# A change to a kernel

A Trainium2 kernel in Tile. Each change is traced through the code before it is run; then its result is given, and at the end why.

## The kernel

This version passes the check below.

~~~python
from contextlib import ExitStack
import numpy as np
import concourse.bass as bass
import concourse.tile as tile
from concourse import mybir
from concourse._compat import with_exitstack
from concourse.masks import make_identity
F32 = mybir.dt.float32
U8 = mybir.dt.uint8
AF = mybir.ActivationFunctionType
ALU = mybir.AluOpType
AX = mybir.AxisListType
PSUM = bass.MemoryType.PSUM
P = 128
B, S, D, H, HD, DF = 32, 128, 256, 16, 16, 1024
KC = D // P
FC = DF // P
GB = 4
GT = GB * S
NG = B // GB
SCALE = HD ** -0.5
BIG = 3.0e38
@with_exitstack
def two_blocks(ctx: ExitStack, tc: tile.TileContext, a: dict, out: bass.AP):
    nc = tc.nc
    def pool(name, bufs, **kw):
        return ctx.enter_context(tc.tile_pool(name=name, bufs=bufs, **kw))
    const = pool("const", 1)
    dram = pool("dram", 1, space=bass.MemoryType.DRAM)
    ps_sc = pool("ps_sc", 2, space=PSUM)
    ps_pt = pool("ps_pt", 2, space=PSUM)
    ps_mm = pool("ps_mm", 2, space=PSUM)
    def mm(shape, name):
        return ps_mm.tile(shape, F32, tag="mm", name=name)
    ident = const.tile([P, P], F32, name="ident")
    make_identity(nc, ident)
    neg_half = const.tile([P, GB], F32, name="neg_half")
    nc.gpsimd.memset(neg_half, -0.5)
    def load_weight(name, rows, cols, eng):
        t = const.tile([P, rows // P, cols], F32, name=f"w_{name}")
        eng.dma_start(out=t, in_=a[name].rearrange("(c p) n -> p c n", p=P))
        return t
    def load_rows(name, src, n):
        t = const.tile([P, n], F32, name=f"r_{name}")
        nc.sync.dma_start(out=t, in_=src.partition_broadcast(P))
        return t
    def load_cols(name):
        v = a[name]
        n = v.shape[0] // P
        t = const.tile([P, n], F32, name=f"c_{name}")
        with nc.allow_non_contiguous_dma(reason="short bias vectors, once"):
            nc.sync.dma_start(out=t, in_=v.rearrange("(c p) -> p c", p=P))
        return t
    mods = {}
    gates = {}
    with tc.tile_pool(name="prep", bufs=1) as prep:
        cond = prep.tile([B, D], F32, name="cond")
        nc.sync.dma_start(out=cond, in_=a["cond_1024"])
        ada = prep.tile([P, KC, 6 * D], F32, name="ada")
        nc.sync.dma_start(out=ada, in_=a["L0_xcond_ada_w"].rearrange("(c p) n -> p c n", p=P))
        lnw = []
        for i in (1, 2, 3):
            t = prep.tile([P, KC, 2 * D], F32, name=f"lnw{i}")
            nc.scalar.dma_start(out=t, in_=a[f"L1_xcond_ln{i}_w"].rearrange("(c p) n -> p c n", p=P))
            lnw.append(t)
        ada_bc = load_cols("L0_xcond_ada_b")
        ln_bc = [load_cols(f"L1_xcond_ln{i}_b") for i in (1, 2, 3)]
        silu = prep.tile([B, D], F32, name="silu")
        nc.scalar.activation(silu, cond, AF.Silu)
        embT = {}
        for name, src in (("raw", cond), ("silu", silu)):
            ps = mm([P, KC, B], f"ps_emb_{name}")
            for c in range(KC):
                nc.tensor.transpose(ps[:, c, :], src[:, c * P:(c + 1) * P], ident[:B, :B])
            t = prep.tile([P, KC, B], F32, name=f"embT_{name}")
            nc.vector.tensor_copy(t, ps)
            embT[name] = t
        def modulation(name, w, emb, bias, col, one):
            ps = mm([P, KC, B], f"ps_mod_{name}")
            t = const.tile([P, KC, B], F32, name=f"mod_{name}")
            for c in range(KC):
                at = col + c * P
                for k in range(KC):
                    nc.tensor.matmul(
                        ps[:, c, :], lhsT=w[:, k, at:at + P], rhs=embT[emb][:, k, :],
                        start=(k == 0), stop=(k == KC - 1),
                    )
            for c in range(KC):
                b = bias[:, col // P + c:col // P + c + 1]
                nc.vector.tensor_scalar(t[:, c, :], ps[:, c, :], b, 1.0 if one else 0.0, ALU.add, ALU.add)
            return t
        for name, at in (("sa", 0), ("ff", 3)):
            mods["L0", name] = (
                modulation(f"{name}_scale", ada, "silu", ada_bc, (at + 1) * D, True),
                modulation(f"{name}_shift", ada, "silu", ada_bc, at * D, False),
            )
        for i in (1, 2, 3):
            mods["L1", i] = (
                modulation(f"ln{i}_gamma", lnw[i - 1], "raw", ln_bc[i - 1], 0, True),
                modulation(f"ln{i}_beta", lnw[i - 1], "raw", ln_bc[i - 1], D, False),
            )
        ada_b = a["L0_xcond_ada_b"]
        for name, at in (("sa", 2 * D), ("ff", 5 * D)):
            gbias = prep.tile([B, D], F32, name=f"gbias_{name}")
            nc.sync.dma_start(out=gbias, in_=ada_b[at:at + D].partition_broadcast(B))
            ps = mm([B, D], f"ps_gate_{name}")
            for k in range(KC):
                nc.tensor.matmul(ps, lhsT=embT["silu"][:, k, :], rhs=ada[:, k, at:at + D],
                                 start=(k == 0), stop=(k == KC - 1))
            t = prep.tile([B, D], F32, name=f"gate_{name}")
            nc.vector.tensor_tensor(t, ps, gbias, ALU.add)
            g = dram.tile([B, D], F32, name=f"gate_dram_{name}")
            nc.sync.dma_start(out=g, in_=t)
            gates[name] = g
        padded = {}
        raw = {}
        for name, cols in (("qkv_w", 3 * D), ("q_w", D), ("k_w", D)):
            if name == "qkv_w":
                w1 = const.tile([P, KC, D], F32, name="w_L1_v1")
                raw[name] = prep.tile([P, KC, 2 * D], F32, name="raw_qk")
                src = a["L1_xcond_qkv_w"].rearrange("(c p) n -> p c n", p=P)
                nc.scalar.dma_start(out=raw[name], in_=src[:, :, 0:2 * D])
                nc.scalar.dma_start(out=w1, in_=src[:, :, 2 * D:3 * D])
            else:
                raw[name] = prep.tile([P, KC, D], F32, name=f"raw_{name}")
                nc.scalar.dma_start(
                    out=raw[name], in_=a[f"L1_xcond_{name}"].rearrange("(c p) n -> p c n", p=P))
        for name, src, at in (("q1", "qkv_w", 0), ("k1", "qkv_w", D), ("q2", "q_w", 0), ("k2", "k_w", 0)):
            t = const.tile([P, KC, H, 2 * HD], F32, name=f"pad_{name}")
            for k in range(KC):
                w = raw[src][:, k, at:at + D].rearrange("p (h d) -> p h d", d=HD)
                nc.gpsimd.tensor_copy(t[:, k, :, 0:16], w)
                nc.gpsimd.tensor_copy(t[:, k, :, 16:24], w[:, :, 8:16])
                nc.gpsimd.tensor_copy(t[:, k, :, 24:32], w[:, :, 0:8])
            padded[name] = t.rearrange("p k h d -> p k (h d)")
    w_qkv = load_weight("L0_xcond_qkv_w", D, 3 * D, nc.sync)
    w_sa = load_weight("L0_xcond_sa_proj_w", D, D, nc.sync)
    w_q = load_weight("L0_xcond_q_w", D, D, nc.sync)
    w_kv = load_weight("L0_xcond_kv_w", D, 2 * D, nc.sync)
    w_ca = load_weight("L0_xcond_ca_proj_w", D, D, nc.sync)
    w_fc1 = load_weight("L0_xcond_fc1_w", D, DF, nc.sync)
    w_fc2 = load_weight("L0_xcond_fc2_w", DF, D, nc.sync)
    w1_sa = load_weight("L1_xcond_sa_out_w", D, D, nc.sync)
    w1_v2 = load_weight("L1_xcond_v_w", D, D, nc.sync)
    w1_ca = load_weight("L1_xcond_ca_out_w", D, D, nc.sync)
    w1_f1 = load_weight("L1_xcond_ffn_w1", D, DF, nc.sync)
    w1_f2 = load_weight("L1_xcond_ffn_w2", DF, D, nc.sync)
    c_qkv = load_cols("L0_xcond_qkv_b")
    c_q = load_cols("L0_xcond_q_b")
    c_kv = load_cols("L0_xcond_kv_b")
    c_fc1 = load_cols("L0_xcond_fc1_b")
    c_f1 = load_cols("L1_xcond_ffn_b1")
    r_v = load_rows("v", a["L0_xcond_qkv_b"][2 * D:3 * D], D)
    r_sa = load_rows("sa", a["L0_xcond_sa_proj_b"], D)
    r_vc = load_rows("vc", a["L0_xcond_kv_b"][D:2 * D], D)
    r_ca = load_rows("ca", a["L0_xcond_ca_proj_b"], D)
    r_fc2 = load_rows("fc2", a["L0_xcond_fc2_b"], D)
    r_f2 = load_rows("f2", a["L1_xcond_ffn_b2"], D)
    rope = const.tile([P, S], F32, name="rope")
    nc.sync.dma_start(out=rope, in_=a["rope"])
    fold = const.tile([P, P], F32, name="fold")
    nc.sync.dma_start(out=fold, in_=a["fold"])
    parity = const.tile([P, 2], F32, name="parity")
    nc.sync.dma_start(out=parity, in_=a["parity"])
    p_in = pool("p_in", 2)
    p_x = pool("p_x", 4)
    p_t = pool("p_t", 2)
    p_1 = pool("p_1", 1)
    p_p = pool("p_p", 3)
    p_s = pool("p_s", 4)
    def bcast(v, n):
        return v.unsqueeze(1).to_broadcast([P, n, v.shape[1]])
    def normed_T(x, eps, mod, g, name):
        mv = p_s.tile([P, GB, 2], F32, tag="mv", name=f"mv_{name}")
        for b in range(GB):
            st = p_s.tile([P, 6], F32, tag="st", name=f"st_{name}_{b}")
            nc.vector.bn_stats(st, x[:, b, :])
            nc.vector.bn_aggr(mv[:, b, :], st)
        ve = p_s.tile([P, GB], F32, tag="ve", name=f"ve_{name}")
        nc.gpsimd.tensor_scalar(ve, mv[:, :, 1], eps, None, ALU.add)
        rstd = p_s.tile([P, GB], F32, tag="rstd", name=f"rstd_{name}")
        nc.gpsimd.tensor_tensor(rstd, ve, neg_half, ALU.pow)
        xn = p_1.tile([P, GB, D], F32, tag="xn", name=f"xn_{name}")
        for b in range(GB):
            nc.vector.tensor_scalar(xn[:, b, :], x[:, b, :], mv[:, b, 0:1], rstd[:, b:b + 1],
                                    ALU.subtract, ALU.mult)
        xt = p_t.tile([P, KC, GT], F32, tag="xt", name=f"xt_{name}")
        for c in range(KC):
            ps = mm([P, GT], f"ps_xt_{name}_{c}")
            for b in range(GB):
                nc.tensor.transpose(ps[:, b * S:(b + 1) * S], xn[:, b, c * P:(c + 1) * P], ident)
            if mod is None:
                nc.vector.tensor_copy(xt[:, c, :], ps)
                continue
            scale, shift = mod
            for b in range(GB):
                at = g * GB + b
                cut = slice(b * S, (b + 1) * S)
                if b % 2:
                    nc.scalar.activation(xt[:, c, cut], ps[:, cut], AF.Identity,
                                         bias=shift[:, c, at:at + 1], scale=scale[:, c, at:at + 1])
                else:
                    nc.vector.tensor_scalar(xt[:, c, cut], ps[:, cut], scale[:, c, at:at + 1],
                                            shift[:, c, at:at + 1], ALU.mult, ALU.add)
        return xt
    def rows_T(w, col, src, name):
        ps = mm([P, GT], f"ps_{name}")
        for k in range(KC):
            nc.tensor.matmul(ps, lhsT=w[:, k, col:col + P], rhs=src[:, k, :],
                             start=(k == 0), stop=(k == KC - 1))
        return ps
    def values(w, col, src, bias, name):
        v = p_t.tile([P, GB, H, HD + 1], F32, tag="v", name=f"v_{name}")
        nc.gpsimd.memset(v[:, :, :, HD:HD + 1], 1.0)
        for b2 in range(0, GB, 2):
            ps = mm([P, 2, D], f"ps_v_{name}_{b2}")
            for b in range(2):
                for k in range(KC):
                    nc.tensor.matmul(ps[:, b, :], lhsT=src[:, k, (b2 + b) * S:(b2 + b + 1) * S],
                                     rhs=w[:, k, col:col + D], start=(k == 0), stop=(k == KC - 1))
            for b in range(2):
                to = v[:, b2 + b, :, 0:HD]
                frm = ps[:, b, :].rearrange("p (h d) -> p h d", d=HD)
                if bias is None:
                    nc.scalar.copy(to, frm)
                else:
                    nc.vector.tensor_tensor(to, frm, bias.rearrange("p (h d) -> p h d", d=HD), ALU.add)
        return v
    def plain_qk(wq, qcol, qsrc, qb, wk, kcol, ksrc, kb, name):
        q = p_t.tile([P, KC, GT], F32, tag="q", name=f"q_{name}")
        k = p_t.tile([P, KC, 2, GT], F32, tag="k", name=f"k_{name}")
        for c in range(KC):
            ps = rows_T(wq, qcol + c * P, qsrc, f"q_{name}_{c}")
            nc.scalar.activation(q[:, c, :], ps, AF.Identity, bias=qb[:, qcol // P + c:qcol // P + c + 1])
            ps = rows_T(wk, kcol + c * P, ksrc, f"k_{name}_{c}")
            for e in range(2):
                nc.vector.tensor_scalar(k[:, c, e, :], ps, kb[:, kcol // P + c:kcol // P + c + 1],
                                        parity[:, e:e + 1], ALU.add, ALU.mult)
        def scores(b, half):
            sc = ps_sc.tile([P, 2, 4 * S], F32, tag="sc", name=f"sc_{name}_{b}_{half}")
            cut = slice(b * S, (b + 1) * S)
            for c in range(KC):
                for r in range(2):
                    at = 32 * (2 * half + r)
                    nc.tensor.matmul(sc[:, r, c * 2 * S:(c + 1) * 2 * S], lhsT=q[at:at + 32, c, cut],
                                     rhs=k[at:at + 32, c, :, cut], start=True, stop=True)
            return sc, [c * 8 + (2 * half + r) * 2 + e for r in range(2) for c in range(2) for e in range(2)]
        return scores
    def rotary_qk(wq, qsrc, wk, ksrc, name):
        n = 2 * KC
        q = p_t.tile([P, n, GT], F32, tag="q", name=f"q_{name}")
        k = p_t.tile([P, n, GT], F32, tag="k", name=f"k_{name}")
        def turned(to, ps):
            nc.vector.tensor_tensor(to.rearrange("p (b s) -> p b s", s=S),
                                    ps.rearrange("p (b s) -> p b s", s=S), bcast(rope, GB), ALU.mult)
        for c in range(n):
            ps = rows_T(wk, c * P, ksrc, f"k_{name}_{c}")
            ku = p_1.tile([P, GT], F32, tag="ku", name=f"ku_{name}_{c}", bufs=2)
            turned(ku, ps)
            ps = rows_T(wq, c * P, qsrc, f"q_{name}_{c}")
            turned(q[:, c, :], ps)
            ps = mm([P, GT], f"ps_kf_{name}_{c}")
            nc.tensor.matmul(ps, lhsT=fold, rhs=ku, start=True, stop=True)
            nc.scalar.copy(k[:, c, :], ps)
        def scores(b, half):
            sc = ps_sc.tile([P, 2, 4 * S], F32, tag="sc", name=f"sc_{name}_{b}_{half}")
            cut = slice(b * S, (b + 1) * S)
            for c in range(n):
                for r in range(2):
                    at = 32 * (2 * half + r)
                    nc.tensor.matmul(sc[:, r, c * S:(c + 1) * S], lhsT=q[at:at + 32, c, cut],
                                     rhs=k[at:at + 32, c, cut], start=True, stop=True)
            return sc, [c * 4 + 2 * half + r for r in range(2) for c in range(n)]
        return scores
    def attention(scores, v, maskb, name):
        ot = p_1.tile([P, KC, GT], F32, tag="ot", name=f"ot_{name}")
        for b in range(GB):
            av = mm([P, H, HD + 1], f"av_{name}_{b}")
            for half in range(2):
                sc, heads = scores(b, half)
                sc = sc.rearrange("p r (j s) -> p (r j) s", s=S)
                n = len(heads)
                p = p_p.tile([P, n, S], F32, tag="p", name=f"p_{name}_{b}_{half}")
                frm = sc
                if maskb is not None:
                    nc.vector.tensor_tensor(p, sc, bcast(maskb[:, b, :], n), ALU.add)
                    frm = p
                top = p_s.tile([P, n], F32, tag="top", name=f"top_{name}_{b}_{half}")
                nc.vector.tensor_reduce(top, frm, AX.X, ALU.max)
                nc.vector.tensor_tensor(p, frm, top.unsqueeze(2).to_broadcast([P, n, S]), ALU.subtract)
                nc.scalar.activation(p, p, AF.Exp, scale=SCALE)
                for j0 in range(0, n, 4):
                    ps = ps_pt.tile([P, 4, S], F32, tag="pt", name=f"pt_{name}_{b}_{half}_{j0}")
                    for j in range(4):
                        nc.tensor.transpose(ps[:, j, :], p[:, j0 + j, :], ident)
                    pt = p_p.tile([P, 4, S], F32, tag="ptS", name=f"ptS_{name}_{b}_{half}_{j0}")
                    nc.scalar.copy(pt, ps)
                    for j in range(4):
                        h = heads[j0 + j]
                        nc.tensor.matmul(av[:, h, :], lhsT=pt[:, j, :], rhs=v[:, b, h, :],
                                         start=True, stop=True)
            rs = p_s.tile([P, H, 1], F32, tag="rs", name=f"rs_{name}_{b}")
            nc.vector.reciprocal(rs, av[:, :, HD:HD + 1])
            o = p_1.tile([P, H, HD], F32, tag="o", name=f"o_{name}_{b}", bufs=2)
            nc.vector.tensor_tensor(o, av[:, :, 0:HD], rs.to_broadcast([P, H, HD]), ALU.mult)
            of = o.rearrange("p h d -> p (h d)")
            ps = mm([P, KC, S], f"ps_ot_{name}_{b}")
            for c in range(KC):
                nc.tensor.transpose(ps[:, c, :], of[:, c * P:(c + 1) * P], ident)
            nc.scalar.copy(ot[:, :, b * S:(b + 1) * S], ps)
        return [ot[:, c, :] for c in range(KC)]
    def project(x, lhs, n, w, bias, gate, name):
        if bias is not None:
            for b in range(GB):
                if gate is None:
                    nc.gpsimd.tensor_tensor(x[:, b, :], x[:, b, :], bias, ALU.add)
                else:
                    gb = p_1.tile([P, D], F32, tag="gb", name=f"gb_{name}_{b}")
                    nc.gpsimd.tensor_tensor(gb, gate[:, b, :], bias, ALU.mult)
                    nc.gpsimd.tensor_tensor(x[:, b, :], x[:, b, :], gb, ALU.add)
        y = p_x.tile([P, GB, D], F32, tag="x", name=f"x_{name}")
        for b2 in range(0, GB, 2):
            ps = mm([P, 2, D], f"ps_{name}_{b2}")
            for b in range(2):
                for k in range(n):
                    nc.tensor.matmul(ps[:, b, :], lhsT=lhs[k][:, (b2 + b) * S:(b2 + b + 1) * S],
                                     rhs=w[:, k, :], start=(k == 0), stop=(k == n - 1))
            cut = slice(b2, b2 + 2)
            if gate is None:
                nc.vector.tensor_tensor(y[:, cut, :], ps, x[:, cut, :], ALU.add)
            else:
                t = p_1.tile([P, 2, D], F32, tag="gt", name=f"gt_{name}_{b2}")
                nc.vector.tensor_tensor(t, ps, gate[:, cut, :], ALU.mult)
                nc.gpsimd.tensor_tensor(y[:, cut, :], t, x[:, cut, :], ALU.add)
        return y
    def feed_forward(x, xt, w1, b1, w2, b2, gate, name):
        ht = []
        for tag in ("q", "k"):
            t = p_t.tile([P, FC // 2, GT], F32, tag=tag, name=f"ht_{tag}_{name}")
            ht += [t[:, f, :] for f in range(FC // 2)]
        for f in range(FC):
            ps = rows_T(w1, f * P, xt, f"h_{name}_{f}")
            nc.scalar.activation(ht[f], ps, AF.Gelu, bias=b1[:, f:f + 1])
        return project(x, ht, FC, w2, b2, gate, name)
    def load_gate(which, g):
        t = p_1.tile([P, GB, D], F32, tag="gate", name=f"gate_{which}_{g}")
        nc.sync.dma_start(out=t, in_=gates[which][g * GB:(g + 1) * GB, :].partition_broadcast(P))
        return t
    for g in range(NG):
        bs = slice(g * GB, (g + 1) * GB)
        x = p_x.tile([P, GB, D], F32, tag="x", name=f"xin_{g}")
        nc.sync.dma_start(out=x, in_=a["x"][bs].rearrange("b s d -> s b d"))
        cx = p_1.tile([P, GB, D], F32, tag="cx", name=f"cx_{g}")
        nc.sync.dma_start(out=cx, in_=a["ctx_1024"][bs].rearrange("b s d -> s b d"))
        m8 = p_in.tile([P, GB, S], U8, tag="m8", name=f"m8_{g}")
        nc.sync.dma_start(out=m8, in_=a["mask_BxS2_bf0"][bs, :].partition_broadcast(P))
        maskb = p_1.tile([P, GB, S], F32, tag="maskb", name=f"maskb_{g}")
        nc.vector.tensor_scalar(maskb, m8, -BIG, BIG, ALU.mult, ALU.mult)
        gate_sa = load_gate("sa", g)
        gate_ff = load_gate("ff", g)
        cxt = p_t.tile([P, KC, GT], F32, tag="cxt", name=f"cxt_{g}")
        for c in range(KC):
            ps = mm([P, GT], f"ps_cxt_{g}_{c}")
            for b in range(GB):
                nc.tensor.transpose(ps[:, b * S:(b + 1) * S], cx[:, b, c * P:(c + 1) * P], ident)
            nc.vector.tensor_copy(cxt[:, c, :], ps)
        n = f"a{g}"
        xt = normed_T(x, 1e-6, mods["L0", "sa"], g, n)
        scores = plain_qk(w_qkv, 0, xt, c_qkv, w_qkv, D, xt, c_qkv, n)
        v = values(w_qkv, 2 * D, xt, r_v, n)
        x = project(x, attention(scores, v, None, n), KC, w_sa, r_sa, gate_sa, n)
        n = f"b{g}"
        xt = normed_T(x, 1e-6, None, g, n)
        scores = plain_qk(w_q, 0, xt, c_q, w_kv, 0, cxt, c_kv, n)
        v = values(w_kv, D, cxt, r_vc, n)
        x = project(x, attention(scores, v, maskb, n), KC, w_ca, r_ca, None, n)
        n = f"c{g}"
        xt = normed_T(x, 1e-6, mods["L0", "ff"], g, n)
        x = feed_forward(x, xt, w_fc1, c_fc1, w_fc2, r_fc2, gate_ff, n)
        n = f"d{g}"
        xt = normed_T(x, 1e-5, mods["L1", 1], g, n)
        scores = rotary_qk(padded["q1"], xt, padded["k1"], xt, n)
        v = values(w1, 0, xt, None, n)
        x = project(x, attention(scores, v, None, n), KC, w1_sa, None, None, n)
        n = f"e{g}"
        xt = normed_T(x, 1e-5, mods["L1", 2], g, n)
        scores = rotary_qk(padded["q2"], xt, padded["k2"], cxt, n)
        v = values(w1_v2, 0, cxt, None, n)
        x = project(x, attention(scores, v, None, n), KC, w1_ca, None, None, n)
        n = f"f{g}"
        xt = normed_T(x, 1e-5, mods["L1", 3], g, n)
        x = feed_forward(x, xt, w1_f1, c_f1, w1_f2, r_f2, None, n)
        nc.sync.dma_start(out=out[bs].rearrange("b s d -> s b d"), in_=x)
_TRANSPOSED = [f"L1_xcond_{n}" for n in (
    "ln1_w", "ln2_w", "ln3_w", "qkv_w", "sa_out_w", "q_w", "k_w", "v_w", "ca_out_w", "ffn_w1", "ffn_w2")]
def _constants():
    row = np.arange(P)
    half = HD // 2
    inv = 1.0 / np.float32(10000.0) ** (np.arange(half, dtype=np.float32) / np.float32(half))
    ang = np.arange(S, dtype=np.float32)[None, :] * inv[row % half][:, None].astype(np.float32)
    sign = np.where(row % HD < half, -1.0, 1.0)[:, None]
    rope = np.where((row % 32 < HD)[:, None], np.cos(ang), sign * np.sin(ang))
    fold = (row[:, None] // 32 == row[None, :] // 32) & (row[:, None] % HD == row[None, :] % HD)
    parity = np.stack([row // HD % 2 == 0, row // HD % 2 == 1], 1)
    return {k: np.ascontiguousarray(v, np.float32) for k, v in (("rope", rope), ("fold", fold), ("parity", parity))}
def kernel(**inputs):
    import concourse.bacc as bacc
    from concourse.bass_utils import run_bass_kernel_spmd
    nc = bacc.Bacc("TRN2", target_bir_lowering=False, num_devices=1)
    arrays, args = {}, {}
    for name, v in {**inputs, **_constants()}.items():
        v = np.asarray(v)
        if name in _TRANSPOSED:
            v = v.T
        if v.dtype == np.bool_:
            v = v.view(np.uint8)
        v = np.ascontiguousarray(v)
        arrays[f"in_{name}"] = v
        args[name] = nc.dram_tensor(f"in_{name}", v.shape, mybir.dt.from_np(v.dtype), kind="ExternalInput").ap()
    out = nc.dram_tensor("out", (B, S, D), F32, kind="ExternalOutput").ap()
    with tile.TileContext(nc) as tc:
        two_blocks(tc, args, out)
    r = run_bass_kernel_spmd(nc, [arrays], core_ids=[0])
    return r.results[0]["out"]
~~~

## The check

Each version is built for the chip and then run in the instruction-level simulator with its race detector on. The run must end, and the outputs must be finite and agree with the reference within bounds. A version can fail by a data race, a semaphore race, a deadlock, NaN or inf, wrong values, a read of memory that it has not written, or a refusal by the build. The simulator fills memory that was never written with NaN and refuses most reads of bytes that still belong to an earlier tile. Tile gives a tile its slot at its first write; tiles of one tag take their slots in the order in which the code first writes them, while other ready work may be reordered; a deadlock over slots is found when the kernel is built.

## Change 1, to the kernel above

~~~diff
--- before.py
+++ after.py
@@ -20,6 +20,11 @@
 NG = B // GB
 SCALE = HD ** -0.5
 BIG = 3.0e38
+LEAD = 24
+class Stream:
+    def __init__(self, pool, i):
+        self.one = pool(f"one{i}", 1)
+        self.x = pool(f"x{i}", 2)
 @with_exitstack
 def two_blocks(ctx: ExitStack, tc: tile.TileContext, a: dict, out: bass.AP):
     nc = tc.nc
@@ -162,15 +167,12 @@
     nc.sync.dma_start(out=fold, in_=a["fold"])
     parity = const.tile([P, 2], F32, name="parity")
     nc.sync.dma_start(out=parity, in_=a["parity"])
-    p_in = pool("p_in", 2)
-    p_x = pool("p_x", 4)
-    p_t = pool("p_t", 2)
-    p_1 = pool("p_1", 1)
     p_p = pool("p_p", 3)
     p_s = pool("p_s", 4)
+    streams = [Stream(pool, i) for i in range(2)]
     def bcast(v, n):
         return v.unsqueeze(1).to_broadcast([P, n, v.shape[1]])
-    def normed_T(x, eps, mod, g, name):
+    def normed_T(wm, x, eps, mod, g, name):
         mv = p_s.tile([P, GB, 2], F32, tag="mv", name=f"mv_{name}")
         for b in range(GB):
             st = p_s.tile([P, 6], F32, tag="st", name=f"st_{name}_{b}")
@@ -180,11 +182,12 @@
         nc.gpsimd.tensor_scalar(ve, mv[:, :, 1], eps, None, ALU.add)
         rstd = p_s.tile([P, GB], F32, tag="rstd", name=f"rstd_{name}")
         nc.gpsimd.tensor_tensor(rstd, ve, neg_half, ALU.pow)
-        xn = p_1.tile([P, GB, D], F32, tag="xn", name=f"xn_{name}")
+        xn = wm.one.tile([P, GB, D], F32, tag="y", name=f"xn_{name}")
         for b in range(GB):
             nc.vector.tensor_scalar(xn[:, b, :], x[:, b, :], mv[:, b, 0:1], rstd[:, b:b + 1],
                                     ALU.subtract, ALU.mult)
-        xt = p_t.tile([P, KC, GT], F32, tag="xt", name=f"xt_{name}")
+        yield
+        xt = wm.one.tile([P, KC, GT], F32, tag="xt", name=f"xt_{name}")
         for c in range(KC):
             ps = mm([P, GT], f"ps_xt_{name}_{c}")
             for b in range(GB):
@@ -202,6 +205,7 @@
                 else:
                     nc.vector.tensor_scalar(xt[:, c, cut], ps[:, cut], scale[:, c, at:at + 1],
                                             shift[:, c, at:at + 1], ALU.mult, ALU.add)
+            yield
         return xt
     def rows_T(w, col, src, name):
         ps = mm([P, GT], f"ps_{name}")
@@ -209,8 +213,8 @@
             nc.tensor.matmul(ps, lhsT=w[:, k, col:col + P], rhs=src[:, k, :],
                              start=(k == 0), stop=(k == KC - 1))
         return ps
-    def values(w, col, src, bias, name):
-        v = p_t.tile([P, GB, H, HD + 1], F32, tag="v", name=f"v_{name}")
+    def values(wm, w, col, src, bias, name):
+        v = wm.one.tile([P, GB, H, HD + 1], F32, tag="v", name=f"v_{name}")
         nc.gpsimd.memset(v[:, :, :, HD:HD + 1], 1.0)
         for b2 in range(0, GB, 2):
             ps = mm([P, 2, D], f"ps_v_{name}_{b2}")
@@ -225,10 +229,11 @@
                     nc.scalar.copy(to, frm)
                 else:
                     nc.vector.tensor_tensor(to, frm, bias.rearrange("p (h d) -> p h d", d=HD), ALU.add)
+            yield
         return v
-    def plain_qk(wq, qcol, qsrc, qb, wk, kcol, ksrc, kb, name):
-        q = p_t.tile([P, KC, GT], F32, tag="q", name=f"q_{name}")
-        k = p_t.tile([P, KC, 2, GT], F32, tag="k", name=f"k_{name}")
+    def plain_qk(wm, wq, qcol, qsrc, qb, wk, kcol, ksrc, kb, name):
+        q = wm.one.tile([P, KC, GT], F32, tag="q", name=f"q_{name}")
+        k = wm.one.tile([P, KC, 2, GT], F32, tag="k", name=f"k_{name}")
         for c in range(KC):
             ps = rows_T(wq, qcol + c * P, qsrc, f"q_{name}_{c}")
             nc.scalar.activation(q[:, c, :], ps, AF.Identity, bias=qb[:, qcol // P + c:qcol // P + c + 1])
@@ -236,6 +241,7 @@
             for e in range(2):
                 nc.vector.tensor_scalar(k[:, c, e, :], ps, kb[:, kcol // P + c:kcol // P + c + 1],
                                         parity[:, e:e + 1], ALU.add, ALU.mult)
+            yield
         def scores(b, half):
             sc = ps_sc.tile([P, 2, 4 * S], F32, tag="sc", name=f"sc_{name}_{b}_{half}")
             cut = slice(b * S, (b + 1) * S)
@@ -246,22 +252,23 @@
                                      rhs=k[at:at + 32, c, :, cut], start=True, stop=True)
             return sc, [c * 8 + (2 * half + r) * 2 + e for r in range(2) for c in range(2) for e in range(2)]
         return scores
-    def rotary_qk(wq, qsrc, wk, ksrc, name):
+    def rotary_qk(wm, wq, qsrc, wk, ksrc, name):
         n = 2 * KC
-        q = p_t.tile([P, n, GT], F32, tag="q", name=f"q_{name}")
-        k = p_t.tile([P, n, GT], F32, tag="k", name=f"k_{name}")
+        q = wm.one.tile([P, n, GT], F32, tag="q", name=f"q_{name}")
+        k = wm.one.tile([P, n, GT], F32, tag="k", name=f"k_{name}")
         def turned(to, ps):
             nc.vector.tensor_tensor(to.rearrange("p (b s) -> p b s", s=S),
                                     ps.rearrange("p (b s) -> p b s", s=S), bcast(rope, GB), ALU.mult)
         for c in range(n):
             ps = rows_T(wk, c * P, ksrc, f"k_{name}_{c}")
-            ku = p_1.tile([P, GT], F32, tag="ku", name=f"ku_{name}_{c}", bufs=2)
+            ku = wm.one.tile([P, GT], F32, tag="z", name=f"ku_{name}_{c}", bufs=2)
             turned(ku, ps)
             ps = rows_T(wq, c * P, qsrc, f"q_{name}_{c}")
             turned(q[:, c, :], ps)
             ps = mm([P, GT], f"ps_kf_{name}_{c}")
             nc.tensor.matmul(ps, lhsT=fold, rhs=ku, start=True, stop=True)
             nc.scalar.copy(k[:, c, :], ps)
+            yield
         def scores(b, half):
             sc = ps_sc.tile([P, 2, 4 * S], F32, tag="sc", name=f"sc_{name}_{b}_{half}")
             cut = slice(b * S, (b + 1) * S)
@@ -272,8 +279,8 @@
                                      rhs=k[at:at + 32, c, cut], start=True, stop=True)
             return sc, [c * 4 + 2 * half + r for r in range(2) for c in range(n)]
         return scores
-    def attention(scores, v, maskb, name):
-        ot = p_1.tile([P, KC, GT], F32, tag="ot", name=f"ot_{name}")
+    def attention(wm, scores, v, maskb, name):
+        ot = wm.one.tile([P, KC, GT], F32, tag="y", name=f"ot_{name}")
         for b in range(GB):
             av = mm([P, H, HD + 1], f"av_{name}_{b}")
             for half in range(2):
@@ -287,6 +294,8 @@
                     frm = p
                 top = p_s.tile([P, n], F32, tag="top", name=f"top_{name}_{b}_{half}")
                 nc.vector.tensor_reduce(top, frm, AX.X, ALU.max)
+                if maskb is not None:
+                    nc.vector.tensor_scalar(top, top, 2.0, 0.5, ALU.mult, ALU.mult)
                 nc.vector.tensor_tensor(p, frm, top.unsqueeze(2).to_broadcast([P, n, S]), ALU.subtract)
                 nc.scalar.activation(p, p, AF.Exp, scale=SCALE)
                 for j0 in range(0, n, 4):
@@ -301,24 +310,25 @@
                                          start=True, stop=True)
             rs = p_s.tile([P, H, 1], F32, tag="rs", name=f"rs_{name}_{b}")
             nc.vector.reciprocal(rs, av[:, :, HD:HD + 1])
-            o = p_1.tile([P, H, HD], F32, tag="o", name=f"o_{name}_{b}", bufs=2)
+            o = wm.one.tile([P, H, HD], F32, tag="o", name=f"o_{name}_{b}", bufs=2)
             nc.vector.tensor_tensor(o, av[:, :, 0:HD], rs.to_broadcast([P, H, HD]), ALU.mult)
             of = o.rearrange("p h d -> p (h d)")
             ps = mm([P, KC, S], f"ps_ot_{name}_{b}")
             for c in range(KC):
                 nc.tensor.transpose(ps[:, c, :], of[:, c * P:(c + 1) * P], ident)
             nc.scalar.copy(ot[:, :, b * S:(b + 1) * S], ps)
+            yield
         return [ot[:, c, :] for c in range(KC)]
-    def project(x, lhs, n, w, bias, gate, name):
+    def project(wm, x, lhs, n, w, bias, gate, name):
         if bias is not None:
             for b in range(GB):
                 if gate is None:
                     nc.gpsimd.tensor_tensor(x[:, b, :], x[:, b, :], bias, ALU.add)
                 else:
-                    gb = p_1.tile([P, D], F32, tag="gb", name=f"gb_{name}_{b}")
+                    gb = wm.one.tile([P, D], F32, tag="gb", name=f"gb_{name}_{b}")
                     nc.gpsimd.tensor_tensor(gb, gate[:, b, :], bias, ALU.mult)
                     nc.gpsimd.tensor_tensor(x[:, b, :], x[:, b, :], gb, ALU.add)
-        y = p_x.tile([P, GB, D], F32, tag="x", name=f"x_{name}")
+        y = wm.x.tile([P, GB, D], F32, tag="x", name=f"x_{name}")
         for b2 in range(0, GB, 2):
             ps = mm([P, 2, D], f"ps_{name}_{b2}")
             for b in range(2):
@@ -329,68 +339,86 @@
             if gate is None:
                 nc.vector.tensor_tensor(y[:, cut, :], ps, x[:, cut, :], ALU.add)
             else:
-                t = p_1.tile([P, 2, D], F32, tag="gt", name=f"gt_{name}_{b2}")
+                t = wm.one.tile([P, 2, D], F32, tag="z", name=f"gt_{name}_{b2}", bufs=2)
                 nc.vector.tensor_tensor(t, ps, gate[:, cut, :], ALU.mult)
                 nc.gpsimd.tensor_tensor(y[:, cut, :], t, x[:, cut, :], ALU.add)
+            yield
         return y
-    def feed_forward(x, xt, w1, b1, w2, b2, gate, name):
+    def feed_forward(wm, x, xt, w1, b1, w2, b2, gate, name):
         ht = []
         for tag in ("q", "k"):
-            t = p_t.tile([P, FC // 2, GT], F32, tag=tag, name=f"ht_{tag}_{name}")
+            t = wm.one.tile([P, FC // 2, GT], F32, tag=tag, name=f"ht_{tag}_{name}")
             ht += [t[:, f, :] for f in range(FC // 2)]
         for f in range(FC):
             ps = rows_T(w1, f * P, xt, f"h_{name}_{f}")
             nc.scalar.activation(ht[f], ps, AF.Gelu, bias=b1[:, f:f + 1])
-        return project(x, ht, FC, w2, b2, gate, name)
-    def load_gate(which, g):
-        t = p_1.tile([P, GB, D], F32, tag="gate", name=f"gate_{which}_{g}")
+            if f % 2:
+                yield
+        return (yield from project(wm, x, ht, FC, w2, b2, gate, name))
+    def load_gate(wm, which, g):
+        t = wm.one.tile([P, GB, D], F32, tag="gate", name=f"gate_{which}_{g}")
         nc.sync.dma_start(out=t, in_=gates[which][g * GB:(g + 1) * GB, :].partition_broadcast(P))
         return t
-    for g in range(NG):
+    def group(wm, g):
         bs = slice(g * GB, (g + 1) * GB)
-        x = p_x.tile([P, GB, D], F32, tag="x", name=f"xin_{g}")
+        x = wm.x.tile([P, GB, D], F32, tag="x", name=f"xin_{g}")
         nc.sync.dma_start(out=x, in_=a["x"][bs].rearrange("b s d -> s b d"))
-        cx = p_1.tile([P, GB, D], F32, tag="cx", name=f"cx_{g}")
+        cx = wm.one.tile([P, GB, D], F32, tag="y", name=f"cx_{g}")
         nc.sync.dma_start(out=cx, in_=a["ctx_1024"][bs].rearrange("b s d -> s b d"))
-        m8 = p_in.tile([P, GB, S], U8, tag="m8", name=f"m8_{g}")
+        m8 = wm.one.tile([P, GB, S], U8, tag="m8", name=f"m8_{g}")
         nc.sync.dma_start(out=m8, in_=a["mask_BxS2_bf0"][bs, :].partition_broadcast(P))
-        maskb = p_1.tile([P, GB, S], F32, tag="maskb", name=f"maskb_{g}")
-        nc.vector.tensor_scalar(maskb, m8, -BIG, BIG, ALU.mult, ALU.mult)
-        gate_sa = load_gate("sa", g)
-        gate_ff = load_gate("ff", g)
-        cxt = p_t.tile([P, KC, GT], F32, tag="cxt", name=f"cxt_{g}")
+        maskb = wm.one.tile([P, GB, S], F32, tag="maskb", name=f"maskb_{g}")
+        nc.vector.tensor_scalar(maskb, m8, -BIG, None, ALU.mult)
+        gate_sa = load_gate(wm, "sa", g)
+        cxt = wm.one.tile([P, KC, GT], F32, tag="cxt", name=f"cxt_{g}")
         for c in range(KC):
             ps = mm([P, GT], f"ps_cxt_{g}_{c}")
             for b in range(GB):
                 nc.tensor.transpose(ps[:, b * S:(b + 1) * S], cx[:, b, c * P:(c + 1) * P], ident)
             nc.vector.tensor_copy(cxt[:, c, :], ps)
+            yield
         n = f"a{g}"
-        xt = normed_T(x, 1e-6, mods["L0", "sa"], g, n)
-        scores = plain_qk(w_qkv, 0, xt, c_qkv, w_qkv, D, xt, c_qkv, n)
-        v = values(w_qkv, 2 * D, xt, r_v, n)
-        x = project(x, attention(scores, v, None, n), KC, w_sa, r_sa, gate_sa, n)
+        xt = yield from normed_T(wm, x, 1e-6, mods["L0", "sa"], g, n)
+        scores = yield from plain_qk(wm, w_qkv, 0, xt, c_qkv, w_qkv, D, xt, c_qkv, n)
+        v = yield from values(wm, w_qkv, 2 * D, xt, r_v, n)
+        o = yield from attention(wm, scores, v, None, n)
+        x = yield from project(wm, x, o, KC, w_sa, r_sa, gate_sa, n)
+        gate_ff = load_gate(wm, "ff", g)
         n = f"b{g}"
-        xt = normed_T(x, 1e-6, None, g, n)
-        scores = plain_qk(w_q, 0, xt, c_q, w_kv, 0, cxt, c_kv, n)
-        v = values(w_kv, D, cxt, r_vc, n)
-        x = project(x, attention(scores, v, maskb, n), KC, w_ca, r_ca, None, n)
+        xt = yield from normed_T(wm, x, 1e-6, None, g, n)
+        scores = yield from plain_qk(wm, w_q, 0, xt, c_q, w_kv, 0, cxt, c_kv, n)
+        v = yield from values(wm, w_kv, D, cxt, r_vc, n)
+        o = yield from attention(wm, scores, v, maskb, n)
+        x = yield from project(wm, x, o, KC, w_ca, r_ca, None, n)
         n = f"c{g}"
-        xt = normed_T(x, 1e-6, mods["L0", "ff"], g, n)
-        x = feed_forward(x, xt, w_fc1, c_fc1, w_fc2, r_fc2, gate_ff, n)
+        xt = yield from normed_T(wm, x, 1e-6, mods["L0", "ff"], g, n)
+        x = yield from feed_forward(wm, x, xt, w_fc1, c_fc1, w_fc2, r_fc2, gate_ff, n)
         n = f"d{g}"
-        xt = normed_T(x, 1e-5, mods["L1", 1], g, n)
-        scores = rotary_qk(padded["q1"], xt, padded["k1"], xt, n)
-        v = values(w1, 0, xt, None, n)
-        x = project(x, attention(scores, v, None, n), KC, w1_sa, None, None, n)
+        xt = yield from normed_T(wm, x, 1e-5, mods["L1", 1], g, n)
+        scores = yield from rotary_qk(wm, padded["q1"], xt, padded["k1"], xt, n)
+        v = yield from values(wm, w1, 0, xt, None, n)
+        o = yield from attention(wm, scores, v, None, n)
+        x = yield from project(wm, x, o, KC, w1_sa, None, None, n)
         n = f"e{g}"
-        xt = normed_T(x, 1e-5, mods["L1", 2], g, n)
-        scores = rotary_qk(padded["q2"], xt, padded["k2"], cxt, n)
-        v = values(w1_v2, 0, cxt, None, n)
-        x = project(x, attention(scores, v, None, n), KC, w1_ca, None, None, n)
+        xt = yield from normed_T(wm, x, 1e-5, mods["L1", 2], g, n)
+        scores = yield from rotary_qk(wm, padded["q2"], xt, padded["k2"], cxt, n)
+        v = yield from values(wm, w1_v2, 0, cxt, None, n)
+        o = yield from attention(wm, scores, v, None, n)
+        x = yield from project(wm, x, o, KC, w1_ca, None, None, n)
         n = f"f{g}"
-        xt = normed_T(x, 1e-5, mods["L1", 3], g, n)
-        x = feed_forward(x, xt, w1_f1, c_f1, w1_f2, r_f2, None, n)
+        xt = yield from normed_T(wm, x, 1e-5, mods["L1", 3], g, n)
+        x = yield from feed_forward(wm, x, xt, w1_f1, c_f1, w1_f2, r_f2, None, n)
         nc.sync.dma_start(out=out[bs].rearrange("b s d -> s b d"), in_=x)
+    def stream(i):
+        for g in range(i, NG, 2):
+            yield from group(streams[i], g)
+    running = [stream(0), stream(1)]
+    for _ in range(LEAD):
+        next(running[0])
+    while running:
+        for r in list(running):
+            if next(r, True):
+                running.remove(r)
 _TRANSPOSED = [f"L1_xcond_{n}" for n in (
     "ln1_w", "ln2_w", "ln3_w", "qkv_w", "sa_out_w", "q_w", "k_w", "v_w", "ca_out_w", "ffn_w1", "ffn_w2")]
 def _constants():
@@ -412,8 +440,6 @@
         v = np.asarray(v)
         if name in _TRANSPOSED:
             v = v.T
-        if v.dtype == np.bool_:
-            v = v.view(np.uint8)
         v = np.ascontiguousarray(v)
         arrays[f"in_{name}"] = v
         args[name] = nc.dram_tensor(f"in_{name}", v.shape, mybir.dt.from_np(v.dtype), kind="ExternalInput").ap()
~~~

### Trace

1. Hunks in order.
- `LEAD = 24` and `class Stream`: two pools per stream, `one{i}` with 1 buffer and `x{i}` with 2.
- `p_in`, `p_x`, `p_t`, `p_1` go; `p_p` (3) and `p_s` (4) stay, shared by both streams.
- `normed_T`: a generator; `xn` moves to tag "y", `xt` gets one buffer.
- `values`, `plain_qk`, `rotary_qk`: one buffer for `v`, `q`, `k`; `ku` goes to tag "z" with 2.
- `attention`: `ot` goes to tag "y"; with a mask, `top` is multiplied by 2.0 and then 0.5.
- `project`, `feed_forward`: `gt` goes to "z", with yields added.
- `group`: `cx` goes to "y"; `maskb` is `m8 * -BIG` once; `gate_ff` is loaded after the first `project`.
- The driver interleaves two streams.
- `kernel`: the bool-to-uint8 view is removed.

2. Can tag "y" with one slot lock up? The order in a group is `cx`, `xn_a`, `ot_a`, `xn_b`, `ot_b`, `xn_c`, `xn_d`, `ot_d`, `xn_e`, `ot_e`, `xn_f`. The readers of `cx` are the cxt transposes, issued before `xn_a` is written. `xn` is read only by the transposes before `return xt`, ahead of `ot`. `ot` is read only by `project`, ahead of the next `xn`. Every release lies before the next first write, so "y" closes.

3. Tag "x" has two slots. `xin` takes slot 0 and `x_a` slot 1; `x_b` needs slot 0, whose last reader is the add in `project` a. The sixth result, `x_f`, lands in slot 0, so the next `xin` takes slot 1, free after `project` f's reads. The output DMA holds only `x_f`. No cycle is found.

4. Tag "gate" has one slot. `gate_sa` is last read in `project` a, and `load_gate(wm, "ff", g)` comes after it. `gate_ff` is last read in `project` c, before the next group's `gate_sa`. In `feed_forward`, `ht_q` and `ht_k` follow the attention that last read `q` and `k`. "z" has two rotating slots whose readers follow directly.

5. Does a tile of a shared pool stay live across a yield, so that the other stream could starve it? `mv`, `ve` and `rstd` end with the `xn` loop, before the first yield. `av`, `rs`, `top`, `p`, `ptS` and the mm tiles of one `b` are all consumed before attention's yield. In `project`, `ps` is read before its yield. With mm at 2 slots, `av` is read for the last time before `ps_ot` is first written. Nothing shared crosses a yield.

6. The driver: yields give None, so `next(r, True)` is falsy until a stream ends, and then True removes it. Group start gives 2 yields and phase a gives 3+2+2+4+2 = 13, so 24 leading steps stay inside group 0. Each stream runs g = i, i+2, i+4, i+6, and all eight groups are covered.

7. The mask. Formerly 1 became `-BIG*BIG` = -inf; now it becomes -3e38. For a row with an unmasked entry, `top` is an ordinary score, and doubling then halving is exact. A masked entry gives about -3e38 minus `top`, and Exp at SCALE 0.25 gives 0. A fully masked row would have `top` = -3e38, which doubles past fp32 range to -inf and leads to inf, where the old code gave NaN from -inf minus -inf. That case was non-finite before too, so the passing inputs do not hold it unless it was tolerated. VectorE reads and writes `top` in SBUF in place with immediates, which is legal.

8. The removed view: `mybir.dt.from_np(v.dtype)` now sees whatever dtype the mask has. If it is bool, the result depends on `from_np`, whose lines are left out, as is the mask's dtype. `m8` is U8, and the load is issued from `nc.sync`. This stays undecided.

9. Space, per partition, one stream, in bytes: y 4096, xt 4096, v 4*16*17*4 = 4352, q 8192, k 8192, z 2*2048 = 4096, o 2*1024 = 2048, gb 1024, gate 4096, m8 512, maskb 2048, cxt 4096. The sum is 46848. x adds 2*4096 = 8192, giving 55040. Two streams take 110080. The four removed pools took 1024 + 16384 + 57856 + 27648 = 102912, so the growth is 7168.

10. The rest. `p_p`: p 3*4096 plus ptS 3*2048 = 18432. `p_s`, at 32-byte padding: 4*(5*32 + 64) = 896. Const weights: 6144 + 2048 + 2048 + 4096 + 2048 + 8192 + 8192 for L0 and w1_sa, w1_v2, w1_ca 6144, w1_f1 and w1_f2 16384, together 55296. `w_L1_v1` 2048. Four pads 4*4096 = 16384. Ten mods 10*256 = 2560. Six row vectors 6144. ident, rope and fold 1536. neg_half and parity 64. Column biases 64 + 8*32 = 320. Const is 84352.

11. Total: 84352 + 110080 + 18432 + 896 = 213760. The Trainium skill's SBUF page gives 224 KiB active less 16 KiB of DMA-descriptor scratch, about 208 KiB: 229376 - 16384 = 212992. The total is 768 over. Is padding to blame? Unpadded, `p_s` is 736, neg_half 16, parity 8 and the columns 208, saving 160 + 16 + 24 + 112 = 312. That leaves 213448, still 456 over. The old total, 213760 - 7168 = 206592, fits, in agreement with the passing code.

12. Could other room offset this? `prep` is closed before the stream pools open, so it is not in the sum. Every const counted is either a tag of its own by name or read in the group loop, and a pool keeps its slots while it is open. PSUM is unchanged: 2 sc tiles of two banks, 2 pt and 2 mm, making 8 banks.

13. Weighing: the tags, yields and mask arithmetic hold up. The certain-looking fault is the SBUF sum, over by 768 bytes padded or 456 unpadded, met while the kernel is built. The bool dtype, should it fail, would also be met at build. The margin is small and the limit is stated as approximate, so some doubt remains. The forecast is a refusal by the build for lack of space.

Verdict before the run: the build refuses it (chance of passing: 35 in 100).

### Result

The version was refused by the build.

~~~text
ValueError: Not enough space for pool "x1" with 8 kb per partition, max_allocated=0 in MemoryType.SB. There was 7.09375 kb per partition left
  Pool allocated at kernel.py:32
  line 448, in kernel: two_blocks(tc, args, out)
~~~

## Trying a fix

Step 11 found it: SBUF is overfull. Pool "x1", two 4096-byte slots, needs 8 kb and finds 7.09375 kb: 928 bytes short, against 768 counted. A repair must free those; `gb` can share tag "o", whose tiles are equally large and dead before `project`.

~~~diff
--- before.py
+++ after.py
@@ -326,5 +326,5 @@
                     nc.gpsimd.tensor_tensor(x[:, b, :], x[:, b, :], bias, ALU.add)
                 else:
-                    gb = wm.one.tile([P, D], F32, tag="gb", name=f"gb_{name}_{b}")
+                    gb = wm.one.tile([P, D], F32, tag="o", name=f"gb_{name}_{b}", bufs=2)
                     nc.gpsimd.tensor_tensor(gb, gate[:, b, :], bias, ALU.mult)
                     nc.gpsimd.tensor_tensor(x[:, b, :], x[:, b, :], gb, ALU.add)
~~~

Dropping tag "gb" frees 1024 bytes in each stream, 2048 in all, against 928 missing; 1120 remain. Each `gb` is read by the next Pool add, and each `o` by transposes issued before `project`, so the two slots of "o" release in code order. A hidden second fault could be the mask's dtype after the removed view, although tensor creation was passed before the refusal. Passing is the likelier outcome. Chance of passing: 80 in 100.

The patched version passed the check.

The run confirms that the bytes freed suffice and that sharing tag "o" brings no deadlock or race; the patched version was not run on a chip. The mask's dtype, which the forecast left open, did not stop it. The patch cures the fault for the check and keeps the two streams. It gives up an early `gb` product: its first write now waits for an earlier `o` tile's transposes. No other line needed mending.

## Why change 1 failed

The rule is Tile's: each tag holds its `bufs` slots at the size of its largest tile while the pool is open, whether or not two tags are ever live together. The message supplies the space left. Before the change, one set of `p_in`, `p_x`, `p_t` and `p_1` served all groups, and that single set kept the sum within the limit.

On a chip. The build refuses this version, so no program exists and nothing reaches a chip.

The trace in hindsight. The forecast was right and for the true cause. Steps 9 to 11 decided it: the stream sum of 55040, the const sum of 84352 and the growth of 7168 all recount.

One value differs from the message. Step 11, "The total is 768 over", and its 456 unpadded: the message gives 8192 - 7264 = 928. The 160 bytes between 768 and 928 are not explained by printed lines. Step 13 repeats the two figures.

Step 8 rested on the unprinted `from_np` and mask dtype. The patched version keeps that removal and passes, so the doubt is settled for this check. It also keeps the doubled `top` of step 7 and the interleaving of steps 2 to 6.

To carry over. When a change gives each of two interleaved streams its own set of pools, add every tag's `bufs` times its largest tile, over all the SBUF pools open at once, const and the shared ones included, in bytes against the limit, since one 1 KiB tag kept separate per stream can decide it.
